# A change to a kernel

A Trainium2 kernel in raw Bass. Each change is traced through the code before it is run; then its result is given, and at the end why.

## The inputs

The reference program's inputs, by name, type and shape:

~~~text
x: float32 [4, 512, 128]
cond_1024: float32 [4, 128]
ctx_1024: float32 [4, 77, 128]
L0_xcond_attn1_wq: float32 [128, 1024]
L0_xcond_attn1_wk: float32 [128, 1024]
L0_xcond_attn1_wv: float32 [128, 1024]
L0_xcond_attn1_wo: float32 [1024, 128]
L0_xcond_attn1_bo: float32 [128]
L0_xcond_attn2_wq: float32 [128, 1024]
L0_xcond_attn2_wk: float32 [128, 1024]
L0_xcond_attn2_wv: float32 [128, 1024]
L0_xcond_attn2_wo: float32 [1024, 128]
L0_xcond_attn2_bo: float32 [128]
L0_xcond_ff_w1: float32 [128, 1024]
L0_xcond_ff_b1: float32 [1024]
L0_xcond_ff_w2: float32 [512, 128]
L0_xcond_ff_b2: float32 [128]
L0_xcond_norm1_w: float32 [128, 256]
L0_xcond_norm1_b: float32 [256]
L0_xcond_norm2_w: float32 [128, 256]
L0_xcond_norm2_b: float32 [256]
L0_xcond_norm3_w: float32 [128, 256]
L0_xcond_norm3_b: float32 [256]
L0_ffn_ln_g: float32 [128]
L0_ffn_ln_b: float32 [128]
L0_ffn_Wq: float32 [128, 1024]
L0_ffn_Wk: float32 [128, 1024]
L0_ffn_Wv: float32 [128, 1024]
L0_ffn_q_scale: float32 [16, 1, 64]
L0_ffn_k_scale: float32 [16, 1, 64]
L0_ffn_Wo: float32 [1024, 128]
L0_ffn_gate_w: float32 [128, 8]
L0_ffn_gate_b: float32 [8]
L0_ffn_w1: float32 [8, 128, 512]
L0_ffn_b1: float32 [8, 512]
L0_ffn_w2: float32 [8, 512, 128]
L0_ffn_b2: float32 [8, 128]
L1_xcond_W: float32 [128, 128]
L1_xcond_kernel: float32 [256, 384]
L1_xcond_recurrent_kernel: float32 [128, 384]
L1_xcond_bias: float32 [384]
L1_ffn_gate_w: float32 [8, 128]
L1_ffn_w1: float32 [8, 128, 512]
L1_ffn_w2: float32 [8, 512, 128]
~~~

## The kernel

This version passes the check below. Parts that the changes do not touch are left out, as marked.

~~~python
import math
from contextlib import ExitStack
import concourse.bass as bass
from concourse import mybir
F32 = mybir.dt.float32
BF16 = mybir.dt.bfloat16
U32 = mybir.dt.uint32
ALU = mybir.AluOpType
ACT = mybir.ActivationFunctionType
AX = mybir.AxisListType
P = 128
B = 4
S = 512
NT = S // P
CTX = 77
CPAD = 96
NP = 8
HD = 64
# ... lines 19 to 23 left out
BANK = 512
# ... lines 25 to 107 left out
def attention(nc, spent, name, h_cols, y, wqkv, wo, weights, ident, out_bias=None, masks=None, norm=None, q_scale=1.0, on_pool=None, then=None):
# ... lines 109 to 112 left out
    def keys(n):
# ... lines 114 to 118 left out
    with ExitStack() as ctx:
# ... lines 120 to 167 left out
        def _(pe):
# ... lines 169 to 179 left out
            def square_sums(it):
                wait_positive(pe, s_exp, it * U)
                for i in range(2):
                    wait_positive(pe, s_sq, it * 2 + i + 1)
                    for j in range(2):
                        half = slice(HD * j, HD * j + HD)
                        last = pe.matmul(sc[2 + i][half, :], ones_half[half, half], sq[half, i, :], start=True, stop=True,
                                         tile_position=(HD * j, HD * j))
# ... lines 188 to 194 left out
            def scores(it, n):
                for j in range(2):
# ... lines 197 to 202 left out
                    last = pe.matmul(sc[u % 4][:, 0:keys(n)], q_sb[HD * j:HD * j + HD, tile(n) * P:(tile(n) + 1) * P],
                                     k_sb[HD * j:HD * j + HD, 0:keys(n)], start=True, stop=not causal)
                    if not causal:
                        last.then_inc(s_sc, 1)
                if causal:
                    for j in range(2):
                        pe.matmul(sc[(2 * n + j) % 4][:, keys(n) - P:keys(n)], masks[0], masks[1], start=False, stop=True)\
# ... lines 210 to 218 left out
            def values(it, n):
# ... lines 220 to 223 left out
                for kt in range(ktiles(n)):
                    for j in range(2):
                        last = pe.matmul(ot[HD * j:HD * j + HD, tile(n) * P:(tile(n) + 1) * P], v_sb[:, kt, HD * j:HD * j + HD],
                                         probs_t[:, (2 * n + j) % 4, kt, :], start=kt == 0,
                                         stop=kt == ktiles(n) - 1, tile_position=(0, HD * j))
# ... lines 229 to 277 left out
        def _(act):
# ... lines 279 to 297 left out
            def exponentials(it, u):
                wait_positive(act, s_max, it * U + u + 1)
                act.activation(probs[:, u % 4, 0:keys(u // 2)], sc[u % 4][:, 0:keys(u // 2)], ACT.Exp,
# ... lines 301 to 348 left out
        def _(dve):
            def maximum(it, u):
                wait_positive(dve, s_sc, it * U + u + 1)
                dve.tensor_reduce(negmax[:, u:u + 1], sc[u % 4][:, 0:keys(u // 2)], axis=AX.X, op=ALU.max,
                                  negate=True).then_inc(s_max, 1)
            def normalise(it, u):
# ... lines 355 to 357 left out
                row = probs[:, u % 4, 0:keys(u // 2)]
# ... lines 359 to 429 left out
def first_causal(nc, spent, name, h_cols, y, wqkv, wo, weights, ident, masks, norm, q_scale, kc, vc):
# ... lines 431 to 435 left out
    with ExitStack() as ctx:
# ... lines 437 to 466 left out
        def _(pe):
# ... lines 468 to 477 left out
            def square_sums(it, i):
                pe.wait_ge(s_sq, it * 2 + i + 1)
                wait_positive(pe, s_ln, it * 2 + i)
                for j in range(2):
                    half = slice(HD * j, HD * j + HD)
                    last = pe.matmul(ss[half, :], ones_half[half, half], sq[half, i, :], start=True, stop=True,
                                     tile_position=(HD * j, HD * j))
                last.then_inc(s_ss, 1)
            def scores(it, j):
# ... lines 487 to 490 left out
                for b in range(B):
                    pe.matmul(sc[j][:, place(b)], q_sb[half, place(b)], kc[half, it, b, 0:P], start=b == 0, stop=False, skip_group_check=True)
                for b in range(B):
                    last = pe.matmul(sc[j][:, place(b)], masks[0], masks[1], start=False, stop=True, skip_group_check=True)
# ... lines 495 to 501 left out
            def values(it):
# ... lines 503 to 505 left out
                for b in range(B):
                    for j in range(2):
                        half = slice(HD * j, HD * j + HD)
                        last = pe.matmul(ot[half, place(b)], vc[:, it, b, 0, half], probs_t[:, j, place(b)], start=True, stop=True,
                                         tile_position=(0, HD * j))
# ... lines 511 to 645 left out
def context_attention(nc, spent, name, h_cols, y, keys, outs, s_outs, ident, out_bias, then, ahead, x, x_bias):
    H = 2 * NP
    NTT = B * NT
    HALF = H // 2 * CTX
    CHUNKS = -(-H * CTX // P)
    with ExitStack() as ctx:
# ... lines 652 to 658 left out
        sc = [ctx.enter_context(nc.psum_tensor(f"{name}_sc{i}", [P, 2 * BANK], F32)) for i in range(2)]
        pt = [ctx.enter_context(nc.psum_tensor(f"{name}_pt{i}", [P, BANK], F32)) for i in range(3)]
        po = ctx.enter_context(nc.psum_tensor(f"{name}_po", [P, BANK], F32))
# ... lines 662 to 673 left out
        def scored(u):
            return sc[u % 2][:].rearrange("p (k w) -> p k w", w=BANK)[:, :, 0:4 * CTX].rearrange("p k (h s) -> p k h s", s=CTX)
        def heads(t):
            return t.rearrange("p (h s) -> p h s", s=CTX)
        def banks(t):
            return t.rearrange("p (k h s) -> p k h s", k=2, s=CTX)
        def half_of(u):
            return probs[:, u // 2 % 3, u % 2 * HALF:(u % 2 + 1) * HALF]
        def turned(b):
            return sc[b // 2][:, b % 2 * BANK:(b % 2 + 1) * BANK]
        @block.tensor
        def _(pe):
            def scores(i):
                for half in range(2):
                    u = 2 * i + half
                    wait_positive(pe, s_shift, u - 1)
                    for k in range(2):
                        h = half * H // 2 + k * H // 4
                        last = pe.matmul(sc[u % 2][:, k * BANK:k * BANK + 4 * CTX], h_cols[:, i * P:(i + 1) * P],
                                         keys[:, i // NT, h:h + 4, :].rearrange("p h s -> p (h s)"), start=True, stop=True)
# ... lines 694 to 750 left out
        def _(pool):
            pool.memset(probs[:, :, H * CTX:CHUNKS * P], 0.0).then_inc(s_pad, 1)
# ... lines 753 to 760 left out
            for u in range(2 * NTT):
# ... lines 762 to 765 left out
                pool.tensor_tensor(row, row, rtotal[:, u % 2, :].rearrange("p (h a) -> p h a", a=1).broadcast_to([P, H // 2, CTX]),
# ... lines 767 to 770 left out
        def _(dve):
# ... lines 772 to 774 left out
            def shift(u):
                dve.wait_ge(s_top, u + 1)
                wait_positive(dve, s_exp, u - 1)
                by_head = top[:, u % 2, :].rearrange("p (k h a) -> p k h a", k=2, a=1).broadcast_to([P, 2, H // 4, CTX])
# ... lines 779 to 830 left out
def feed_forward(nc, spent, h_cols, x, y, weights):
    with ExitStack() as ctx:
# ... lines 833 to 844 left out
        def _(pe):
            pe.sem_inc(s_down, 1)
            pe.wait_ge(s_w, 48)
            with pe.Fori(0, B) as b:
# ... lines 849 to 855 left out
                for f in range(FC):
                    pe.wait_ge(s_hid, b * FC + f + 2)
                    for j in range(NT):
                        last = pe.matmul(down[:, j * P:(j + 1) * P], hidden[:, f, j * P:(j + 1) * P], w2_sb[:, f, :],
                                         start=f == 0 and j == 0, stop=f == FC - 1, skip_group_check=True)
# ... lines 861 to 888 left out
def first_experts(nc, spent, name, h_cols, acc, gates, w1, w2, weights):
    w1_sb, w2_sb, b1_sb, s_w, s_b1 = weights
    RING = len(s_w)
    with ExitStack() as ctx:
# ... lines 893 to 908 left out
        def _(pe):
# ... lines 910 to 915 left out
            def second_product(e):
                wait_positive(pe, s_acc, e - 1)
                for f in range(FC):
                    pe.wait_ge(s_gelu, e * FC + f + 1)
                    for j in range(B):
                        last = pe.matmul(down[e % 2][:, j * P:(j + 1) * P], hidden[:, e % 2, f, j * P:(j + 1) * P], w2_sb[:, e % RING, f, :],
                                         start=f == 0 and j == 0, stop=f == FC - 1, skip_group_check=True)
# ... lines 923 to 946 left out
def best_experts(nc, name, h_cols, h_rows, x, gw, ident, numbers, known, scratch, w1, w2, out, s_out):
    UNITS, RING = E * B, 8
    with ExitStack() as ctx:
# ... lines 950 to 1018 left out
        def _(pe):
            def fill_in(n):
                for _ in range(n):
                    pe.matmul(sums[0][:], fill[:, 0:P], fill[:], start=True, stop=True)
# ... lines 1023 to 1046 left out
            for r in range(4, TOPK // 8):
                pe.wait_ge(s_best, r)
                fill_in(2)
# ... lines 1050 to 1053 left out
            fill_in(14)
            def spread_result(i, e, b):
                pe.wait_ge(s_spread, place(i) + 1)
                pe.wait_ge(s_result, i + 1)
                for j in range(NT):
                    last = pe.matmul(sums[b // 2][:, j * P:(j + 1) * P], spread[:, place(i) % 2, j * P:(j + 1) * P], result[:, i % RING, :],
                                     start=e == 0 and j == 0, stop=e == E - 1, skip_group_check=True)
# ... lines 1061 to 1222 left out
def recurrence_tables(nc, name, ctx_t, ctx_k, w_t, k_ctx, bias_rows, is_key, score_w, gate_w):
    with ExitStack() as ctx:
        s_mm = ctx.enter_context(nc.semaphore(f"{name}_mm"))
        ps = [ctx.enter_context(nc.psum_tensor(f"{name}_ps{i}", [P, BANK], F32)) for i in range(4)]
# ... lines 1227 to 1234 left out
        def _(dve):
            dve.wait_ge(s_mm, 1)
            dve.tensor_copy(score_w, ps[0][:, 0:B * CPAD])
# ... lines 1238 to 1247 left out
def recurrence(nc, x_t, score_w, gate_w, h_w, x_w, mask_l, mask_r, h0_t, spare, x_products, later):
    with ExitStack() as ctx:
        def sb(n, w, dt=F32):
            return ctx.enter_context(nc.sbuf_tensor(f"gru_{n}", [P, w], dt))
        def pb(n):
            return ctx.enter_context(nc.psum_tensor(f"gru_{n}", [P, BANK], F32))
# ... lines 1254 to 1270 left out
        ps_sr, ps_tc, ps_ox = pb("ps_sr"), pb("ps_tc"), pb("ps_ox")
        ps_s, ps_r, ps_total = ps_sr[:, 0:CTX + 1], ps_sr[:, P:P + GATE_C], ps_sr[:, P + 32:P + 33]
        ps_t, ps_cz = ps_tc[:, 0:3 * B], ps_tc[:, P:P + 64]
        ps_own, ps_x = ps_ox[:, 0:P], ps_ox[:, P:4 * P]
        (s_init, s_load, s_table, s_score, s_turnedmm, s_ownmm, s_rmm, s_czmm, s_max, s_exp, s_rt, s_own, s_prer, s_thr, s_precz,
         s_thz, s_cin, s_cand, s_tz, s_onez, s_tc, s_h, s_olds, s_hist, s_xmm, s_xrow, s_xout) = (
# ... lines 1277 to 1348 left out
        def state(t):
            at = t % 2 * 3 * B
            return states[:, at + 2:at + 3 * B:3]
# ... lines 1352 to 1369 left out
        def chunks_at(t, first):
            for g, at in EXPERTS.items():
                if 0 <= t - at - first < C:
                    yield g, t - at - first, (g - 1) * C + t - at - first
# ... lines 1374 to 1404 left out
        def _(sp):
# ... lines 1406 to 1418 left out
            def load_rows(k):
                sp.wait_ge(s_xout, 16 * B * (k * CHUNK // P + 1))
                sp.wait_ge(s_own, (k - 1) * CHUNK)
# ... lines 1422 to 1447 left out
        def _(pe):
            def fill_in(n, bank):
                pe.matmul(bank[:, 2 * P:2 * P + n], fill[:, 0:P], fill[:, 0:n], start=True, stop=True)
            def gate_products(bank, lo, hi):
                for k in range(3):
                    for c in range(4):
                        last = pe.matmul(bank[32 * c:32 * c + B, 0:hi - lo], p_t[:, B * k:B * k + B],
                                         gate_w[:, k, GATE_ALL * c + lo:GATE_ALL * c + hi], start=k == 0, stop=k == 2,
                                         tile_position=(0, 32 * c))
# ... lines 1457 to 1468 left out
            def down(g, n, m, of):
# ... lines 1470 to 1476 left out
                for j in of:
                    last = pe.matmul(bk_pair[e % 2][:, j * P:(j + 1) * P], hid[:, m % 2, j * P:(j + 1) * P], w2_sb[:, e % RING, f, :],
                                     start=f == 0 and j == 0, stop=f == FC - 1, skip_group_check=True)
# ... lines 1480 to 1498 left out
            def scores(g, n, m):
# ... lines 1500 to 1504 left out
                for j in range(2):
                    half = slice(HD * j, HD * j + HD)
                    pe.matmul(bk_pair[j][:, 0:cached], q_sb[half, :], kc[half, pair, b, 0:cached], start=True, stop=False, skip_group_check=True)
                if g == 3:
                    for j in range(2):
                        half = slice(HD * j, HD * j + HD)
                        pe.matmul(bk_pair[j][:, 3 * P:S], q_sb[half, :], k_own[half, :], start=False, stop=False, skip_group_check=True)
                for j in range(2):
                    pe.matmul(bk_pair[j][:, g * P:(g + 1) * P], masks[0], masks[1], start=False, stop=True, skip_group_check=True)\
# ... lines 1514 to 1523 left out
            def values(g, n, m):
# ... lines 1525 to 1529 left out
                for kt in range(g + 1):
                    for j in range(2):
                        half = slice(HD * j, HD * j + HD)
                        v = v_own[:, m % 4, half] if kt == 3 else vc[:, pair, b, kt, half]
                        last = pe.matmul(bk_out[half, 0:P], v, turned_probs(g, m)[:, j, kt * P:(kt + 1) * P], start=kt == 0, stop=kt == g,
                                         tile_position=(0, HD * j))
# ... lines 1536 to 1575 left out
                last.then_inc(s_cturn, 1)
            def turn_lists():
                pe.wait_ge(s_crev, 16)
                pe.transpose(bk_pair[1][:, 0:UNITS], best_up, ident[0:UNITS, 0:UNITS])
                pe.transpose(bk_pair[1][:, UNITS:2 * UNITS], places_up, ident[0:UNITS, 0:UNITS]).then_inc(s_clists, 1)
            def gate_logits(at, g):
                pe.wait_ge(s_cols, g)
                pe.wait_ge(s_aexp, 2 * g * U)
                for j in range(B):
                    last = pe.matmul(bk_pair[1][:, j * E:(j + 1) * E], tokens[:, j, g * P:(g + 1) * P], gw, start=True, stop=True)
                last.then_inc(s_lg, 1)
            def turn_gates(at, g):
                pe.wait_ge(s_gate, at + 1)
                for j in range(B):
                    last = pe.transpose(bk_pair[1][0:E, j * P:(j + 1) * P], gate[:, j, :], ident)
                last.then_inc(s_gt, 1)
            def gate_biases(at, g):
                pe.wait_ge(s_gte, at + 1)
                for j in range(B):
                    last = pe.matmul(bk_pair[1][:, j * P:(j + 1) * P], gates_t[:, j * P:(j + 1) * P], b2, start=True, stop=True)
                last.then_inc(s_b2, 1)
            def x_rows_of(g, b, n):
                pe.wait_ge(s_own, BULK[g] + b + 1)
                wait_positive(pe, s_xt, g)
                pe.matmul(ps_x[0:P - CHUNK, :], x_t[:].rearrange("p (t b) -> p b t", b=B)[:, b, g * P + CHUNK:(g + 1) * P], x_w.rearrange("p c g -> p (c g)"),
                          start=True, stop=True).then_inc(s_xmm, 1)
            def ahead_of_gates(t):
                for g, n, m in units_at(t, "turn"):
                    if PACE[g] == 3:
                        turn_qk(g, n, m)
                for g, n, m in units_at(t, "out"):
                    if PACE[g] == 3:
                        project_out(g, n, m)
                for g, n, m in units_at(t, "probs1"):
                    if PACE[g] == 2:
                        turn_probs(g, n, m, 1)
            def after_gates(t):
                busy = False
                for g, b, n in bulk_at(t):
                    x_rows_of(g, b, n)
                    busy = True
                for g, n, m in chunks_at(t, 0):
                    up(g, n, m)
                    busy = True
                for g, n, m in chunks_at(t, 4):
                    down(g, n, m, range(B))
                    busy = True
# ... lines 1623 to 1629 stand in the diff
                for g, n, m in units_at(t, "probs0"):
                    turn_probs(g, n, m, 0)
                    busy = True
                for g, n, m in units_at(t, "probs1"):
                    if PACE[g] == 3:
                        turn_probs(g, n, m, 1)
                        busy = True
                for g, n, m in units_at(t, "scores"):
                    scores(g, n, m)
                    busy = True
                for g, n, m in units_at(t, "out"):
                    if PACE[g] == 2:
                        project_out(g, n, m)
                        busy = True
                for g, n, m in units_at(t, "values"):
                    values(g, n, m)
                    busy = True
                for g, n, m in units_at(t, "turn"):
                    if PACE[g] == 2:
                        turn_qk(g, n, m)
# ... lines 1650 to 1673 stand in the diff
                    for g, b, n in bulk_at(t - 1):
                        pe.wait_ge(s_xrow, n + 1)
                    for c in range(4):
# ... lines 1677 to 1686 stand in the diff
                                     start=True, stop=True, tile_position=(0, 32 * b))
# ... lines 1688 to 1695 stand in the diff
                for c in range(4):
                    last = pe.matmul(ps_own[32 * c:32 * c + B, :], state(t), h_w[:, c, :], start=from_rows(t), stop=True,
                                     tile_position=(0, 32 * c), skip_group_check=True)
                last.then_inc(s_ownmm, 1)
                ahead_of_gates(t)
                pe.wait_ge(s_exp, t + 1)
                gate_products(ps_r, 0, GATE_C).then_inc(s_rmm, 1)
                gate_products(ps_cz, GATE_C, GATE_ALL).then_inc(s_czmm, 1)
        @block.scalar
        def _(act):
            def unit_input(g, n, m):
                act.wait_ge(s_up, m + 1)
                wait_positive(act, s_hid, 2 * (m - 2))
                if n == 0:
                    act.wait_ge(s_val, g * U)
                act.activation(u[:, m % 3, :], bk_in[:], ACT.Identity, bias=b1_sb[:, n // FC, n % FC:n % FC + 1]).then_inc(s_bu, 1)
            def square(g, n, m):
                act.wait_ge(s_bu, m + 1)
                wait_positive(act, s_bth, m - 1)
                act.activation(sq[:, m % 2, :], u[:, m % 3, :], ACT.Square).then_inc(s_bsq, 1)
            def tangent(g, n, m):
                act.wait_ge(s_arg, m + 1)
                wait_positive(act, s_hid, 2 * (m - 1))
                if n < 2:
                    act.wait_ge(s_add, g * U)
                act.activation((bk_turn, bk_out)[m % 2][:], sq[:, m % 2, :], ACT.Tanh).then_inc(s_bth, 1)
            def normalise(at, norm, j):
                act.wait_ge(s_rstd, 4 * at + 4)
                act.activation(normed(norm)[:, j, :], source(norm)[:, j, :], ACT.Identity, bias=nshift[:, j:j + 1],
                               scale=rstd[:, j:j + 1]).then_inc(s_norm, 1)
            def take_rows(at, norm):
                g, which = norm
                act.wait_ge(s_turn, 1 + sum(w != "h" for _, w in NORMS[:at]))
                if which == "g":
                    act.activation(tokens[:, :, g * P:(g + 1) * P], bk_turn[:].rearrange("p (b t) -> p b t", t=P), ACT.Identity,
                                   bias=bias, scale=gain).then_inc(s_cols, 1)
                elif which == "j":
                    act.activation(tokens[:, :, g * P:(g + 1) * P], bk_turn[:].rearrange("p (b t) -> p b t", t=P), ACT.Copy).then_inc(s_jcols, 1)
                else:
                    act.activation(x_t[:].rearrange("p (t b) -> p b t", b=B)[:, :, g * P:(g + 1) * P],
                                   bk_turn[:].rearrange("p (b t) -> p b t", t=P), ACT.Copy).then_inc(s_xt, 1)
            def choice_exponentials():
                act.wait_ge(s_cstep, 2)
                act.activation(choice_probs, choice_shifted, ACT.Exp).then_inc(s_cexp, 1)
            def gate_exponentials(at, g):
                act.wait_ge(s_gstep, 6 * at + 3)
                act.activation(expd[:], shifted[:], ACT.Exp).then_inc(s_gexp, 1)
# ... lines 1743 to 1760 left out
                wait_positive(act, s_asc, 2 * m)
                act.activation(k_own[:] if g == 3 else kc[:, pair, b, g * P:(g + 1) * P], qk_turned[:, P:2 * P], ACT.Copy,
                               scale=qk_gain[:, NP + pair:NP + pair + 1])
                act.activation(q_sb[:], qk_turned[:, 0:P], ACT.Copy, scale=q_gain10[:, pair:pair + 1]).then_inc(s_aq, 1)
            def exponentials(g, n, m, j):
                act.wait_ge(s_amax, 2 * m + j + 1)
                wait_positive(act, s_apt, 2 * (m - 1) + j + 1)
                act.activation(probs[:, j, 0:(g + 1) * P], bk_pair[j][:, 0:(g + 1) * P], ACT.Exp, bias=amax[:, j:j + 1],
                               accum_out=asum[:, j:j + 1]).then_inc(s_aexp, 1)
            def take_turned(g, n, m, j):
                act.wait_ge(s_apt, 2 * m + j + 1)
                wait_positive(act, s_val, m - 1)
                if n < 2:
                    wait_positive(act, s_down, (g - 1) * C)
                act.activation(turned_probs(g, m)[:, j, 0:(g + 1) * P], bk_turn[:, 0:(g + 1) * P], ACT.Copy).then_inc(s_apte, 1)
            def take_out(g, n, m):
                act.wait_ge(s_val, m + 1)
                wait_positive(act, s_awo, m)
                act.activation(o_sb[:], bk_out[:, 0:P], ACT.Copy).then_inc(s_oe, 1)
            def take_x_rows(g, b, n):
                act.wait_ge(s_xmm, n + 1)
                wait_positive(act, s_xout, 16 * n)
                act.activation(x_rows[0:P - CHUNK, :, 0:96], ps_x[0:P - CHUNK, :].rearrange("p (c g) -> p c g", c=4), ACT.Copy).then_inc(s_xrow, 1)
            def after_exp(t):
                for g, n, m in chunks_at(t, 1):
                    square(g, n, m)
                for g, n, m in units_at(t, "take_qk"):
                    if PACE[g] == 3:
                        take_qk(g, n, m)
                for j in range(2):
                    for g, n, m in units_at(t, f"exp{j}"):
                        exponentials(g, n, m, j)
                for g, n, m in units_at(t, "turned1"):
                    if PACE[g] == 2:
                        take_turned(g, n, m, 1)
                for g, n, m in units_at(t, "take_out"):
                    if PACE[g] == 2:
                        take_out(g, n, m)
                for at, norm in norms_at(t, 3):
                    normalise(at, norm, 0)
                    normalise(at, norm, 1)
                for at, g in gating_at(t, 7):
                    gate_exponentials(at, g)
                for at, g in gating_at(t, 9):
                    take_gates(at, g)
                if t == CHOICE + 3:
                    choice_exponentials()
# ... lines 1808 to 1817 stand in the diff
                    take_v(g, n, m)
                for g, n, m in units_at(t, "take_qk"):
                    if PACE[g] == 2:
                        take_qk(g, n, m)
                for g, n, m in units_at(t, "turned0"):
                    take_turned(g, n, m, 0)
                for g, n, m in units_at(t, "turned1"):
                    if PACE[g] == 3:
                        take_turned(g, n, m, 1)
                for g, n, m in units_at(t, "take_out"):
                    if PACE[g] == 3:
                        take_out(g, n, m)
                for at, norm in norms_at(t, 3):
                    normalise(at, norm, 2)
                    normalise(at, norm, 3)
                for at, norm in norms_at(t, 4):
                    if norm[1] != "h":
                        take_rows(at, norm)
                for at, g in gating_at(t, 10):
                    take_biases(at, g)
            act.wait_ge(s_init, n_init)
            act.wait_ge(s_b1, 16)
            act.activation(cand[:], th_r[:, 0:32], ACT.Exp).then_inc(s_table, 1)
            act.wait_ge(s_table, 1)
            for t in range(S):
                act.wait_ge(s_max, t + 1)
                act.wait_ge(s_turnedmm, t + 1)
                act.activation(p_t[:], ps_t, ACT.Exp, bias=negmax[:, 0:1]).then_inc(s_exp, 1)
                after_exp(t)
                act.wait_ge(s_prer, t + 1)
                act.activation(th_r[:, 1:64:2], pre_r[:], ACT.Tanh, scale=0.5).then_inc(s_thr, 1)
                act.wait_ge(s_precz, t + 1)
                act.activation(th_z[:], pre_z, ACT.Tanh, scale=0.5).then_inc(s_thz, 1)
                act.wait_ge(s_cin, t + 1)
                act.activation(cand[:], c_in[:, 1:64:2], ACT.Tanh).then_inc(s_cand, 1)
                act.wait_ge(s_tz, t + 1)
                act.activation(factors[:, 2:3 * B:3], th_z_t[:, 0:B], ACT.Copy, bias=0.5, scale=-0.5).then_inc(s_onez, 1)
                after_candidate(t)
        @block.gpsimd
        def _(pool):
            def argument(g, n, m):
                pool.wait_ge(s_bsq, m + 1)
                pool.tensor_scalar(sq[:, m % 2, :], sq[:, m % 2, :], GELU_CUBE, GELU_LINEAR, ALU.mult, ALU.add).then_inc(s_poly, 1)
                pool.wait_ge(s_poly, m + 1)
                pool.tensor_tensor(sq[:, m % 2, :], sq[:, m % 2, :], u[:, m % 3, :], ALU.mult).then_inc(s_arg, 1)
            def norm_scales(at, norm):
                pool.wait_ge(s_aggr, B * at + B)
                wait_positive(pool, s_norm, B * at)
                pool.tensor_scalar(var[:], mv[:, :, 1], EPS, None, ALU.add).then_inc(s_rstd, 1)
                pool.wait_ge(s_rstd, 4 * at + 1)
                pool.tensor_tensor(rstd[:], var[:], power[:], ALU.pow).then_inc(s_rstd, 1)
                pool.wait_ge(s_rstd, 4 * at + 2)
                pool.tensor_tensor(nshift[:], mv[:, :, 0], rstd[:], ALU.mult).then_inc(s_rstd, 1)
                pool.wait_ge(s_rstd, 4 * at + 3)
                pool.tensor_scalar(nshift[:], nshift[:], -1.0, None, ALU.mult).then_inc(s_rstd, 1)
            def shift_rows(at, g):
                pool.tensor_tensor(own_tiles(x, g), own_tiles(x, g), b_rows, ALU.add).then_inc(s_shift, 1)
            def gain_rows(at, norm):
                pool.wait_ge(s_norm, B * at + B)
                pool.tensor_tensor(xn[:], xn[:], g_rows, ALU.mult).then_inc(s_gain, 1)
            def add_rows(at, norm):
                pool.wait_ge(s_gain, norm[0])
                pool.wait_ge(s_shift, norm[0])
                pool.tensor_tensor(own_tiles(x, norm[0]), own_tiles(x, norm[0]), xn[:], ALU.add).then_inc(s_x, 1)
            def qk_norms(g, n, m):
                pool.wait_ge(s_ss, m + 1)
                wait_positive(pool, s_rows, m)
# ... lines 1885 to 1895 stand in the diff
                    if norm[1] == "h":
                        gain_rows(at, norm)
                for at, norm in norms_at(t, 5):
                    if norm[1] == "h":
# ... lines 1900 to 1912 stand in the diff
            for t in range(S):
                pool.wait_ge(s_h, t + 1)
                pool.tensor_tensor(terms[:, 0:3 * B].rearrange("p (b k) -> p b k", k=3)[:, :, 1:3],
                                   state(t).rearrange("p (b a) -> p b a", a=1).broadcast_to([P, B, 2]),
                                   signs[:].rearrange("p (b k) -> p b k", k=2), ALU.mult).then_inc(s_olds, 1)
                if t:
                    pool.tensor_copy(history[:, (t - 1) * B:t * B], state(t)).then_inc(s_hist, 1)
                after_history(t)
            pool.wait_ge(s_h, S + 1)
            pool.tensor_copy(history[:, (S - 1) * B:S * B], state(S)).then_inc(s_hist, 1)
        @block.vector
        def _(dve):
            def hidden(g, n, m, i):
                half = slice(i * 2 * P, (i + 1) * 2 * P)
                dve.wait_ge(s_bth, m + 1)
                wait_positive(dve, s_down, m - 1)
                dve.scalar_tensor_tensor(out=hid[:, m % 2, half], in0=(bk_turn, bk_out)[m % 2][:, half], scalar=1.0, in1=u[:, m % 3, half],
                                         op0=ALU.add, op1=ALU.mult).then_inc(s_hid, 1)
            def add_expert(g, e, m, j):
                dve.wait_ge(s_down, FC * (m + 1))
                if e:
                    dve.wait_ge(s_acc, (m - 1) * B + j + 1)
                else:
                    dve.wait_ge(s_y, g)
                    dve.wait_ge(s_gstep, 6 * g)
                at = j * NT + g
                dve.scalar_tensor_tensor(out=y[:, at, :], in0=bk_pair[m % 2][:, j * P:(j + 1) * P],
                                         scalar=half_gates[:, at * E + e:at * E + e + 1], in1=y[:, at, :],
                                         op0=ALU.mult, op1=ALU.add).then_inc(s_acc, 1)
            def statistics(at, norm, j):
                g, which = norm
                if which == "g":
                    dve.wait_ge(s_add, g * U)
                elif which == "h":
                    dve.wait_ge(s_acc, g * E * B - B + j + 1)
                elif which == "i":
                    dve.wait_ge(s_x, g)
                else:
                    dve.wait_ge(s_hadd, g + 1)
                dve.bn_stats(stats[:, j, :], source(norm)[:, j, :]).then_inc(s_stat, 1)
            def moments(at, norm, j):
                dve.wait_ge(s_stat, B * at + j + 1)
                wait_positive(dve, s_rstd, 4 * at)
                dve.bn_aggr(mv[:, j, :], stats[:, j, :]).then_inc(s_aggr, 1)
            def spread_rows(of):
                return of[:].rearrange("p (t a) -> p t a", a=1).broadcast_to([P, B, E])
            def gate_bias(at, g):
# ... lines 1960 to 2050 left out
            def before_maximum(t):
# ... lines 2052 to 2059 left out
                for g, n, m in chunks_at(t, 3):
# ... lines 2061 to 2072 left out
                    moments(at, norm, 1)
                for first, do in ((6, gate_bias), (7, gate_shift), (8, gate_reciprocals), (9, gate_halves)):
                    for at, g in gating_at(t, first):
                        do(at, g)
            def after_maximum(t):
                for g, n, m in chunks_at(t, 3):
                    hidden(g, n, m, 1)
                for j in range(2):
                    for g, e, m in experts_at(t, ADDING + j):
                        if e == E - 1:
                            add_expert(g, e, m, 2 * j + 1)
                for g, n, m in units_at(t, "sums"):
                    sum_squares(g, n, m)
                for g, n, m in units_at(t, "rows"):
                    scale_rows(g, n, m)
                for g, n, m in units_at(t, "add"):
                    if PACE[g] == 2:
                        add_out(g, n, m)
                for at, norm in norms_at(t, 0):
                    statistics(at, norm, 2)
                    statistics(at, norm, 3)
                for at, norm in norms_at(t, 1):
                    moments(at, norm, 2)
                    moments(at, norm, 3)
                for first, do in ((6, gate_maximum), (7, gate_sums), (8, gate_product)):
                    for at, g in gating_at(t, first):
                        do(at, g)
                for g in history_at(t, 1):
                    add_states(g)
                for at, do in ((CHOICE + 1, choice_maximum), (CHOICE + 2, choice_shift), (CHOICE + 4, choice_sums), (CHOICE + 5, choice_reciprocals),
                               (CHOICE + 6, choice_product), (CHOICE + 8, take_choice), (TURN + 1, take_lists)):
                    if t == at:
                        do()
                for step, do in enumerate((round_maximum, round_replace, round_index)):
                    for r in round_at(t, step):
                        do(r)
                if REVERSE <= t < REVERSE + 8:
                    reverse_eights(t - REVERSE)
            dve.memset(power[:], -0.5).then_inc(s_init, 1)
            dve.memset(inverse[:], -1.0).then_inc(s_init, 1)
            dve.tensor_scalar(q_gain10[:], qk_gain[:, 0:NP], QK_SCALE, None, ALU.mult).then_inc(s_init, 1)
            dve.memset(th_r[:], 0.0).then_inc(s_init, 1)
            dve.memset(terms[:], 0.0).then_inc(s_init, 1)
            dve.memset(factors[:, 0:3 * B:3], 0.0)
            dve.memset(factors[:, 1:3 * B:3], 1.0).then_inc(s_init, 1)
            dve.memset(signs[:, 0:2 * B:2], -1.0)
            dve.memset(signs[:, 1:2 * B:2], 1.0).then_inc(s_init, 1)
            dve.memset(fill[:], 1.0).then_inc(s_init, 1)
            dve.memset(ps_ox[:], 0.0).then_inc(s_init, 1)
            dve.memset(spare[:, 0:2 * CHUNK * P + 4 * P], 0.0).then_inc(s_init, 1)
            dve.memset(ps_tc[:], 0.0).then_inc(s_init, 1)
            dve.memset(ps_sr[:, 0:P + 32], 0.0)
            dve.memset(ps_sr[:, P + 32:BANK], 1.0).then_inc(s_init, 1)
            dve.memset(own[:], 0.0).then_inc(s_init, 1)
            halved = h_w[:, :, 32:64]
            dve.tensor_scalar(h_w[:, :, 96:P], h_w[:, :, 96:P], 0.5, None, ALU.mult).then_inc(s_init, 1)
            dve.tensor_scalar(halved, halved, 0.5, None, ALU.mult).then_inc(s_init, 1)
            dve.wait_ge(s_init, n_init)
            dve.wait_ge(s_load, 16)
            dve.tensor_copy(state(0), h0[:]).then_inc(s_h, 1)
            for t in range(S):
                before_maximum(t)
                dve.wait_ge(s_score, t + 1)
                dve.tensor_reduce(negmax[:], ps_s[:, 0:CTX], axis=AX.X, op=ALU.max, negate=True).then_inc(s_max, 1)
                after_maximum(t)
                dve.wait_ge(s_ownmm, t + 1)
                if from_rows(t):
                    k = t // CHUNK
                    dve.wait_ge(s_xin[k % 2], 16 * B * sum(from_rows(i * CHUNK) for i in range(k % 2, k + 1, 2)))
                    dve.tensor_tensor(own[:, 0:256:2], ps_own, x_in[:, k % 2, t % CHUNK, :], ALU.add).then_inc(s_own, 1)
                else:
                    dve.tensor_copy(own[:, 0:256:2], ps_own).then_inc(s_own, 1)
                dve.wait_ge(s_rmm, t + 1)
                dve.reciprocal(rtotal[:], ps_total).then_inc(s_rt, 1)
                dve.wait_ge(s_rt, t + 1)
                dve.wait_ge(s_own, t + 1)
                dve.scalar_tensor_tensor(out=pre_r[:], in0=ps_r[:, 0:32], scalar=rtotal[:, 0:1], in1=own[:, 0:64:2],
                                         op0=ALU.mult, op1=ALU.add).then_inc(s_prer, 1)
                dve.wait_ge(s_czmm, t + 1)
                dve.scalar_tensor_tensor(out=c_and_z, in0=ps_cz, scalar=rtotal[:, 0:1], in1=own[:, 64:192:2],
                                         op0=ALU.mult, op1=ALU.add).then_inc(s_precz, 1)
                dve.wait_ge(s_thr, t + 1)
                dve.wait_ge(s_precz, t + 1)
                dve.tensor_tensor_scan(c_in[:], th_r[:], own[:, 192:256], 0.0, ALU.mult, ALU.add).then_inc(s_cin, 1)
                dve.wait_ge(s_thz, t + 1)
                dve.wait_ge(s_olds, t + 1)
                if t:
                    dve.wait_ge(s_hist, t)
                dve.transpose(th_z_t[:], th_z[:]).then_inc(s_tz, 1)
                dve.wait_ge(s_cand, t + 1)
                dve.transpose(terms[:, 0:96:3], cand[:]).then_inc(s_tc, 1)
                dve.wait_ge(s_tc, t + 1)
                dve.wait_ge(s_onez, t + 1)
                at = (t + 1) % 2 * 3 * B
                dve.tensor_tensor_scan(states[:, at:at + 3 * B], factors[:], terms[:, 0:3 * B], 0.0, ALU.mult, ALU.add)\
                   .then_inc(s_h, 1)
def add_history(nc, x, history, ident):
    with ExitStack() as ctx:
        s_tp = ctx.enter_context(nc.semaphore("hist_tp"))
        tp = ctx.enter_context(nc.psum_tensor("hist_tp", [P, S], F32))
        block = ctx.enter_context(nc.Block())
# ... lines 2174 to 2229 left out
def front(nc, spent, x, y, cols_out, eps, ident, s_late, n_late, narrow, columns, tables, ahead):
    H, n_tiles = 2 * NP, B * NT
    ctx_cols, w_sb, s_w, raw, s_raw, keys, outs, scratch, q_scale = tables
    cond_t, norm_w, norm_b, columns_of = columns
    with ExitStack() as ctx:
        def sb(n, shape):
            return ctx.enter_context(nc.sbuf_tensor(f"front_{n}", shape, F32))
        def pb(n):
            return ctx.enter_context(nc.psum_tensor(f"front_{n}", [P, BANK], F32))
# ... lines 2239 to 2242 left out
        k_sb, v_sb = sb("k_sb", [P, 2, B, CTX]), sb("v_sb", [P, 2, B, CTX])
# ... lines 2244 to 2249 left out
        context = ctx_cols.rearrange("p (b s) -> p b s", s=CPAD)[:, :, 0:CTX]
        n_out = B * CTX
        def by_key(bank):
            return bank[:, 0:n_out].rearrange("p (b s) -> p b s", s=CTX)
        @block.sync
        def _(sp):
            ahead(sp)
            for h in range(H):
                sp.wait_ge(s_ot, h + 1)
                sp.dma_start(scratch[:, h * CTX:(h + 1) * CTX, :].rearrange("b k n -> k b n"), raw[:, :, h, :]).then_inc(s_raw, 16)
        @block.tensor
        def _(pe):
# ... lines 2262 to 2281 left out
            for pair in range(NP):
# ... lines 2283 to 2294 left out
                for b in range(B):
                    for j in range(2):
                        last = pe.matmul(po[j][0:CTX, b * P:(b + 1) * P], v_sb[HD * j:HD * j + HD, slot, b, :],
# ... lines 2298 to 2304 left out
        def _(act):
# ... lines 2306 to 2313 left out
            for pair in range(NP):
# ... lines 2315 to 2321 left out
                for j in range(2):
                    act.activation(raw[:, :, 2 * pair + j, :], po[j][0:CTX, :].rearrange("p (b n) -> p b n", n=P), ACT.Copy).then_inc(s_ot, 1)
# ... lines 2324 to 2326 left out
        def _(pool):
            pool.memset(outs[:, :, H * CTX // P, :], 0.0)
# ... lines 2329 to 2332 left out
        def _(dve):
# ... lines 2334 to 2355 left out
            for pair in range(NP):
# ... lines 2357 to 2359 left out
                for j in range(2):
                    dve.wait_ge(s_a, 2 * pair + j + 1)
                    dve.tensor_copy(keys[:, :, 2 * pair + j, :], by_key(pa[j])).then_inc(s_at, 1)
def program(nc, a, out):
    with ExitStack() as ctx:
# ... lines 2365 to 2381 left out
        short = {n: sb(f"c_{n}", list(a[n].shape)) for n in ("b2", "mask_l", "mask_r")}
        c.update({n: t[:] for n, t in short.items()})
        narrow = {n: sb(f"b_{n}", [c[n].shape[0], c[n].shape[1]], BF16) for n in ("masks", "mask_l", "mask_r")}
# ... lines 2385 to 2387 left out
        cross_keys = cross.enter_context(nc.sbuf_tensor("cross_keys", [P, B, 2 * NP, CTX], F32))
        cross_outs = cross.enter_context(nc.sbuf_tensor("cross_outs", [P, B, -(-2 * NP * CTX // P), P], F32))
        s_outs = cleared(nc, spent, "cross_outs_in")
        scratch = nc.dram_tensor("cross_scratch", (B, 2 * NP * CTX, P), F32).ap()
# ... lines 2392 to 2394 left out
        raw = tabled.enter_context(nc.sbuf_tensor("ctab_raw", [CTX, B, 2 * NP, P], F32))
# ... lines 2396 to 2420 left out
        def pair_weights(name):
            return (first.enter_context(nc.sbuf_tensor(f"{name}_w_sb", [P, 3, P], F32)),
                    first.enter_context(nc.sbuf_tensor(f"{name}_wo_sb", [P, P], F32)),
# ... lines 2424 to 2436 left out
        def read_outs(pool):
            whole = 2 * NP * CTX // P
            pool.wait_ge(s_raw, 16 * 2 * NP)
            for b in range(B):
                pool.dma_start(cross_outs[:, b, 0:whole, :], scratch[b, 0:whole * P, :].rearrange("(c p) n -> p c n", p=P)).then_inc(s_outs, 16)
                pool.dma_start(cross_outs[0:2 * NP * CTX - whole * P, b, whole, :], scratch[b, whole * P:2 * NP * CTX, :]).then_inc(s_outs, 16)
# ... lines 2443 to 2463 left out
        with ExitStack() as own:
            kc = own.enter_context(nc.sbuf_tensor("keys", [P, NP, B, 3 * P], F32))
# ... lines 2466 to 2493 left out
            score_w = own.enter_context(nc.sbuf_tensor("score_w", [P, B, CPAD], F32))
# ... lines 2495 to 2500 left out
            recurrence_tables(nc, "tables", c["ctx_t"], c["ctx_k"], c["w_t"], c["k_ctx"],
                              c["bias_rows"], c["is_key"], score_w[:].rearrange("p b s -> p (b s)"), gate_w)
# ... lines 2503 to 2508 left out
            recurrence(nc, x_t, score_w, gate_w, c["r_w"].rearrange("p (c g) -> p c g", c=4),
                       c["x_w"].rearrange("p (c g) -> p c g", c=4), c["mask_l"], c["mask_r"], a["cond_t"], spare, x_products, later)
# ... lines 2511 to 2515 left out
def laid_out(np, i):
# ... lines 2517 to 2546 left out
    ctx_t[:, :, :CTX] = f["ctx_1024"].transpose(2, 0, 1)
# ... lines 2548 to 2559 left out
    a["masks"] = np.concatenate([np.eye(P), np.triu(np.full((P, P), -1e30), 1)], 1).astype(np.float32)
    group, row = np.arange(P) // 32, np.arange(P) % 32
    chunk, batch = np.arange(3 * B) // B, np.arange(3 * B) % B
    a["mask_l"] = np.stack([group == b for b in range(B)] + [64 + row >= CTX]).astype(np.float32)
    a["mask_r"] = np.where(np.stack([batch != b for b in range(B)] + [chunk == 2]), -1e30, 0.0).astype(np.float32)
    a["is_key"] = (32 * np.arange(3)[None, :] + row[:, None] < CTX).astype(np.float32)
# ... lines 2566 to 2583 left out
~~~

## The check

Each version is built for the chip and then run in the instruction-level simulator with its race detector on. The run must end, and the outputs must be finite and agree with the reference within bounds. A version can fail by a data race, a semaphore race, a deadlock, NaN or inf, wrong values, a read of memory that it has not written, or a refusal by the build. The simulator fills memory that was never written with NaN and refuses most reads of bytes that still belong to an earlier tile.

## Change 1, to the kernel above

~~~diff
--- before.py
+++ after.py
@@ -1623,7 +1623,6 @@
                 for at, norm in norms_at(t, 4):
                     if norm[1] != "h":
                         turn_rows(at, norm)
-                        busy = True
                 for g, n, m in units_at(t, "project"):
                     project(g, n, m)
                     busy = True
@@ -1650,24 +1649,22 @@
                         busy = True
                 for at, g in gating_at(t, 5):
                     gate_logits(at, g)
-                    busy = True
                 for at, g in gating_at(t, 8):
                     turn_gates(at, g)
-                    busy = True
                 for at, g in gating_at(t, 9):
                     gate_biases(at, g)
-                    busy = True
                 for g in history_at(t, 0):
                     turn_history(g)
-                    busy = True
                 for at, do in ((CHOICE, choice_logits), (CHOICE + 7, turn_choice), (TURN, turn_lists)):
                     if t == at:
                         do()
-                        busy = True
-                return busy
+                    return busy
             pe.wait_ge(s_init, n_init)
             for t in range(S):
-                busy = t and after_gates(t - 1)
+                if t and not after_gates(t - 1):
+                    pe.wait_ge(s_own, t)
+                    for i in range(6):
+                        fill_in(2 * P, ps_ox)
                 wait_positive(pe, s_own, t)
                 if not from_rows(t):
                     wait_positive(pe, s_xt, t // P)
@@ -1677,10 +1674,6 @@
                         pe.matmul(ps_own[32 * c:32 * c + B, 0:96], x_t[:, B * t:B * (t + 1)], x_w[:, c, :], start=True, stop=False,
                                   tile_position=(0, 32 * c), skip_group_check=True)
                 wait_positive(pe, s_precz, t)
-                pe.matmul(ps_t, mask_l, mask_r, start=True, stop=False, skip_group_check=True)
-                if not busy:
-                    for i in range(2):
-                        fill_in(2 * P, ps_sr)
                 pe.wait_ge(s_h, t + 1)
                 for b in range(B):
                     last = pe.matmul(ps_s[32 * b:32 * b + 32, :], state(t)[:, b:b + 1].broadcast_to([P, 32]), score_w[:, b, 0:CTX + 1],
@@ -1688,8 +1681,9 @@
                 last.then_inc(s_score, 1)
                 for k in range(3):
                     for b in range(B):
-                        last = pe.matmul(ps_t[32 * b:32 * b + 32, B * k:B * k + B], score_w[:, b, 32 * k:32 * k + 32], state(t),
-                                         start=False, stop=True, tile_position=(0, 32 * b), skip_group_check=True)
+                        keys = min(32, CTX - 32 * k)
+                        last = pe.matmul(ps_t[32 * b:32 * b + keys, B * k + b:B * k + b + 1], score_w[:, b, 32 * k:32 * k + keys], state(t)[:, b:b + 1],
+                                         start=True, stop=True, tile_position=(0, 32 * b), skip_group_check=True)
                 last.then_inc(s_turnedmm, 1)
                 for g, b, n in bulk_at(t - 1):
                     pe.wait_ge(s_xrow, n + 1)
@@ -1808,10 +1802,10 @@
             def after_candidate(t):
                 for g, b, n in bulk_at(t):
                     take_x_rows(g, b, n)
+                for g, n, m in chunks_at(t, 2):
+                    tangent(g, n, m)
                 for g, n, m in chunks_at(t, 0):
                     unit_input(g, n, m)
-                for g, n, m in chunks_at(t, 1):
-                    tangent(g, n, m)
                 for g, n, m in units_at(t, "squares"):
                     square_qk(g, n, m)
                 for g, n, m in units_at(t, "take_v"):
@@ -1885,11 +1879,12 @@
                 pool.tensor_scalar(ss[:], ss[:], EPS_L2, None, ALU.add).then_inc(s_rn, 1)
                 pool.wait_ge(s_rn, 2 * m + 1)
                 pool.tensor_tensor(rn[:], ss[:], power[:], ALU.pow).then_inc(s_rn, 1)
-            def scale_probs(g, n, m, j):
+            def scale_probs(t, g, n, m, j):
                 pool.wait_ge(s_aexp, 2 * m + j + 1)
                 pool.tensor_tensor(arsum[:, j:j + 1], asum[:, j:j + 1], inverse[:, 0:1], ALU.pow).then_inc(s_art, 1)
                 pool.wait_ge(s_art, 2 * m + j + 1)
                 row = probs[:, j, 0:(g + 1) * P]
+                pool.wait_ge(s_cin, t + 1)
                 pool.tensor_scalar(row, row, arsum[:, j:j + 1], None, ALU.mult).then_inc(s_apn, 1)
             def after_history(t):
                 for at, norm in norms_at(t, 4):
@@ -1900,13 +1895,13 @@
                         add_rows(at, norm)
                 for at, g in gating_at(t, 5):
                     shift_rows(at, g)
-                for g, n, m in chunks_at(t, 1):
+                for g, n, m in chunks_at(t, 2):
                     argument(g, n, m)
                 for g, n, m in units_at(t, "sums"):
                     qk_norms(g, n, m)
                 for j in range(2):
                     for g, n, m in units_at(t, f"scale{j}"):
-                        scale_probs(g, n, m, j)
+                        scale_probs(t, g, n, m, j)
                 for at, norm in norms_at(t, 2):
                     norm_scales(at, norm)
             pool.wait_ge(s_init, n_init)
~~~

### Trace

1. Hunks in order.
   - `after_gates`: the `busy = True` lines go from `turn_rows`, the gating calls, `turn_history` and the choice calls. `return busy` moves from 16 to 20 spaces.
   - PE loop head: on a step that is not busy there is now a wait `pe.wait_ge(s_own, t)` and six `fill_in(2 * P, ps_ox)`.
   - The mask product into `ps_t` and the fills into `ps_sr` go.
   - The turned scores write `ps_t[32b:32b+keys, B*k+b]`, one column each, with `start=True`.
   - ACT: `tangent` moves from offset 1 to offset 2 and ahead of `unit_input`.
   - Pool: `argument` moves to offset 2. `scale_probs` takes `t` and waits on `s_cin`.

2. Return line. The loop now reads:
   `for at, do in ((CHOICE, choice_logits), (CHOICE + 7, turn_choice), (TURN, turn_lists)):`
   `if t == at:` / `do()` / `return busy`, with the return at the depth of the `if`. Does the return stand inside the `for` body? It does: the `for` is at 16 spaces, and `if` and `return` are both at 20. The first trip takes `at = CHOICE`, perhaps calls `choice_logits`, and returns whatever `t` is. The second and third tuples are never reached.
   - At t = 0 the only comparison is with CHOICE, then the return.
   - At t = CHOICE `choice_logits` is issued, then the return.
   - At t = CHOICE + 7 the comparison is with CHOICE, false, then the return. `turn_choice` is not issued.
   - At t = TURN the result is the same, and `turn_lists` is not issued.

3. Who depends on these two? `turn_lists` is printed: its second transpose carries `.then_inc(s_clists, 1)`. The function just above it ends in `last.then_inc(s_cturn, 1)`, which by its place and name is the turn of the choice. DVE's `after_maximum` still issues `(CHOICE + 8, take_choice)` and `(TURN + 1, take_lists)`. The bodies of those two are left out, so their wait lines cannot be quoted. They take from PSUM what PE turned, one step later each, and DVE and PE are ordered only by semaphores. In the passing kernel, which ran clean under the race detector, each must therefore wait for a count that follows the PE transpose, and `s_clists` has no other purpose visible. With the transposes absent those counts stay at 0. DVE then stops in `after_maximum(CHOICE + 8)`, before its `dve.wait_ge(s_ownmm, t + 1)`. It never issues `s_own`, `s_prer` or `s_h` for that step, so ACT stops at `s_prer`, Pool at `s_h`, and PE at `pe.wait_ge(s_own, t)` one step on. This is a hang.

4. The removed mask product. The product of `mask_l` and `mask_r` puts -1e30 where `batch != b`, and for rows beyond CTX in chunk 2. It reached every element of `ps_t` at each step. What do the unwritten elements hold now? `dve.memset(ps_tc[:], 0.0)` runs once, and the new matmuls write only column `B * k + b` in quadrant b. For b = 0, k = 0 that is partitions 0 to 31, column 0; columns 1 to 3 of that quadrant stay 0. Clearing `has_written` bits leaves data alone, as the Trainium skill's PSUM page says, so the zeros stand at every step. They are written memory, not NaN.

5. ACT then computes `act.activation(p_t[:], ps_t, ACT.Exp, bias=negmax[:, 0:1])` over all 12 columns. An off-batch element gives exp(0 - max), not exp(-1e30) = 0. `gate_products` uses `p_t[:, B * k:B * k + B]` as the stationary operand over all 128 partitions, so column 0 sums rows of batches 1 to 3 with weight exp(-max). The `ps_total` column may take the same terms. Values would be wrong from t = 0, though finite for moderate scores. The run compares outputs only at its end.

6. Shapes of the new product: for k = 2, `keys = min(32, 77 - 64) = 13`. The output is partitions 32b to 32b+12, one column, with a stationary slice of 13 columns. The start partition matches `tile_position=(0, 32 * b)`. Legal. Is `ps_cz`, in the same bank, disturbed? `wait_positive(pe, s_precz, t)` precedes, so DVE has read it. `gate_products` restarts its own columns with `start=k == 0` later. Closed.

7. Fills into `ps_ox[:, 256:512]`. This overlaps `ps_x`, which ACT reads in `take_x_rows`. The fill runs only when `after_gates(t - 1)` is false, and a `bulk_at(t - 1)` entry sets `busy = True`. An earlier bulk read is waited for by `pe.wait_ge(s_xrow, n + 1)` inside the PE step following it, before any later fill. `pe.wait_ge(s_own, t)` orders DVE's read of `ps_own` in the same bank. The cleared bits hurt nothing, since the own-row products after the fill begin a new group. Clean.

8. Tangent at offset 2. Chunk m: `unit_input` at step m (relative), `square` at m+1, `argument` at m+2, `tangent` at m+2, `hidden` at m+3. `tangent(m)` waits `s_arg >= m + 1`, which Pool reaches at step m+2 after `s_h`, already given. `square(m)` at m+1 waits `s_bth >= m - 1`, that is tangent(m-2) at step m: issued earlier. `unit_input(m)` needs `s_hid >= 2 * (m - 2)`, hidden(m-3), at step m in DVE's maximum phase, before ACT's `after_candidate`. For m = 0 and 1 these counts are not positive. No cycle.

9. `scale_probs` waits `s_cin >= t + 1`. DVE gives that before its own waits for `s_thz`, `s_olds` and `s_hist`, and Pool issued the last two for step t before `after_history(t)`. So no cycle through this wait.

10. Weighing. Two faults stand: the return inside the loop, which drops `turn_choice` and `turn_lists` and starves DVE, and the unmasked off-batch weights. The second is present earlier but shows only in finished outputs, while the first stops the run before any comparison. The unseen bodies of `take_choice` and `take_lists` are the one reserve. The forecast is a hang, with wrong values behind it.

Verdict before the run: it deadlocks (chance of passing: 2 in 100).

### Result

The version deadlocked.

~~~text
DeadlockException: Deadlock detected!
simulate(): machine quiescent with 34 timeline(s) still parked — deadlock:
  core 0 I-11166: parked on SemWait { wait: SyncWait { sync_type: semaphore, id: 123, ant_name: Some("gru_own"), wait_mode: sem_ge_imm, wait_value: Some(416), wait_reg: None }, receive_overhead_ns: 0 }
  core 0 I-36986: parked on SemWait { wait: SyncWait { sync_type: semaphore, id: 123, ant_name: Some("gru_own"), wait_mode: sem_ge_imm, wait_value: Some(416), wait_reg: None }, receive_overhead_ns: 29 }
  core 0 I-50126: parked on SemWait { wait: SyncWait { sync_type: semaphore, id: 124, ant_name: Some("gru_prer"), wait_mode: sem_ge_imm, wait_value: Some(416), wait_reg: None }, receive_overhead_ns: 8 }
[cut]
~~~

## Trying a fix

Steps 2 and 3 hold: `gru_own` and `gru_prer` do not reach 416, so DVE likely stalled in t = 415. The return must follow the loop. Steps 4 and 5 hold for the lost mask; `ps_t` needs -1e30 wherever its one-column products never write.

~~~diff
--- before.py
+++ after.py
@@ -1659,5 +1659,5 @@
                     if t == at:
                         do()
-                    return busy
+                return busy
             pe.wait_ge(s_init, n_init)
             for t in range(S):
@@ -2116,5 +2116,6 @@
             dve.memset(ps_ox[:], 0.0).then_inc(s_init, 1)
             dve.memset(spare[:, 0:2 * CHUNK * P + 4 * P], 0.0).then_inc(s_init, 1)
-            dve.memset(ps_tc[:], 0.0).then_inc(s_init, 1)
+            dve.memset(ps_tc[:, 0:3 * B], -1e30)
+            dve.memset(ps_tc[:, 3 * B:BANK], 0.0).then_inc(s_init, 1)
             dve.memset(ps_sr[:, 0:P + 32], 0.0)
             dve.memset(ps_sr[:, P + 32:BANK], 1.0).then_inc(s_init, 1)
~~~

Both dropped transposes are issued again, and the once-written -1e30 survives each `start=True`, as the 1.0 in `ps_total`, on the partitions that `gate_products` does not write, already must. The exponential gives 0 off-batch and beyond CTX, while `ps_cz` keeps its zeros. The two memsets are disjoint and one increments, so `n_init` still fits. The remaining risks are left-out schedules behind the `s_cin` wait and the fills into `ps_ox`; 415 steps ran through most of them. Chance of passing: 88 in 100.

The patched version passed the check.

The run confirms that both hunks together pass the simulator's check; the patched version was not run on a chip. The patch cures the fault and gives up no part of the change. The return hunk was not run alone, so the need for the memset hunk rests on the code; the memset hunk adds no increment, so it cannot be what ended the hang. "Both dropped transposes" miscounts: the two dropped calls are `turn_choice` and `turn_lists`, and `turn_lists` alone issues two. The "most of them" of left-out schedules is a guess.

## Why change 1 failed

The rule is from the code: a wait whose increment is never issued cannot be met. Before the change, `return busy` stood after the loop, so all three tuples were compared at each step. A chip would hang too; the Trainium skill's page on debugging hangs lists unsatisfiable semaphore waits as a cause.

For the values, the mask product had protected the off-batch elements and the rows beyond `CTX` in chunk 2. Without it, they hold whatever the memset left.

The trace in hindsight. The forecast of a hang was right. Steps 2 and 3 decided it and hold. Step 3 rested on left-out lines: the waits of `take_choice` and `take_lists`. The result shows that the 416th `s_own` never came, which fits a stall of DVE before its `s_own` at t = 415. The printed messages name no engine and DVE's own line is not among them, so that PE is one step on is read from the count of 416; which of the two calls stalled DVE stays unprinted.

The second fault, in steps 4 and 5, is zeros where the mask had put -1e30. The patched version does not have it: it fills `ps_tc[:, 0:3 * B]` with -1e30 once, and the new products write only their own columns. That wrong values would follow without this was not run.

To carry over. When a change moves a `return` or drops lines at the end of a Python loop that emits instructions, recheck the depth of the return, list which calls are no longer issued, and look on the other engines for waits on their semaphores.
